# A change to a kernel

A Trainium2 kernel in raw Bass. Each change is traced through the code before it is run; then its result is given, and at the end why.

## The inputs

From the reference program:

~~~python
kernel_name = 'mk_sandwich_d1_jaxref_r8_69c598'
~~~

The reference program's inputs, by name, type and shape:

~~~text
L0_attn_x: float32 [1, 1024, 256]
L0_attn_W_dkv: float32 [256, 128]
L0_attn_W_dq: float32 [256, 128]
L0_attn_W_kr: float32 [256, 64]
L0_attn_W_qc: float32 [16, 128, 64]
L0_attn_W_qr: float32 [16, 128, 64]
L0_attn_W_uk: float32 [16, 128, 64]
L0_attn_W_uv: float32 [16, 128, 16]
L0_attn_W_o: float32 [256, 256]
L0_ffn_gate_W_packed: int32 [2048, 128]
L0_ffn_gate_scales: float32 [2048, 8]
L0_ffn_up_W_packed: int32 [2048, 128]
L0_ffn_up_scales: float32 [2048, 8]
L0_ffn_down_W_packed: int32 [256, 1024]
L0_ffn_down_scales: float32 [256, 64]
~~~

## The kernel

This version passes the check below. Parts that the changes do not touch are left out, as marked.

~~~python
import math
from contextlib import ExitStack
import numpy as np
import concourse.bass as bass
from concourse import mybir
F32 = mybir.dt.float32
F16 = mybir.dt.float16
BF16 = mybir.dt.bfloat16
I32 = mybir.dt.int32
ALU = mybir.AluOpType
ACT = mybir.ActivationFunctionType
AX = mybir.AxisListType
RMAX = bass.bass_isa.ReduceOp.max
T, E = 1024, 256
H, DKV, DC, DR, DH = 16, 128, 64, 64, 16
F = 2048
QB = 32
NB = T // 128
NT = F // 128
HG = 4
G = H // HG
U = NB * HG
EPS = 1e-5
GC = 0.7978845608028654
G3 = 0.044715
XS = 2.0 ** 11
# ... lines 27 to 31 left out
def layer_kernel(nc, x, w_dkv, w_dq, w_kr, w_qc, w_qr, w_uk, w_uv, w_o, gate_w, gate_s, up_w, up_s,
                 down_w, down_s, rope_cos, rope_sin, out):
    with ExitStack() as ctx:
        def sb(name, shape, dt=F32):
            return ctx.enter_context(nc.sbuf_tensor(name, shape, dt))
        def sem(name):
            return ctx.enter_context(nc.semaphore(name))
        X = sb("X", [128, NB, E])
# ... lines 40 to 46 left out
        QH = sb("QH", [128, 2, HG, T], F16)
        QL = sb("QL", [128, 2, HG, T], F16)
        KH = sb("KH", [128, 2, HG, T], F16)
        KL = sb("KL", [128, 2, HG, T], F16)
        PR = sb("PR", [128, 4, 512])
        PT = sb("PT", [128, 2, HG, NB, 128])
# ... lines 53 to 59 stand in the diff
        identb = sb("identb", [128, 128], BF16)
        maskb = sb("maskb", [128, 128], BF16)
        ones = sb("ones", [128, 128])
        st6 = sb("st6", [128, NB, 6])
        mv = sb("mv", [128, NB, 2])
        rs = sb("rs", [128, NB])
# ... lines 66 to 73 left out
        PS = ctx.enter_context(nc.psum_tensor("PS", [128, 8, 512], F32))
# ... lines 75 to 84 left out
        ot = OT[:, :, :].rearrange("p g t -> p (g t)")
        r_uv = ot[:, 3072:3328].rearrange("p (h c) -> p h c", h=H)
        KR2 = ot[:, 3328:3584].rearrange("p (k m) -> p k m", k=2)
        KR2S = ot[:, 3584:3840].rearrange("p (k m) -> p k m", k=2)
# ... lines 89 to 94 stand in the diff
        WUK = WP[:, 6144:8192].rearrange("p (s q c) -> p s q c", s=2, q=H // 2)
        WG = [q[:, 0, :, :].rearrange("p h t -> p (h t)").rearrange("p (k n) -> p k n", k=2)
# ... lines 97 to 99 left out
        WD = [WP[:, 4096 * s:4096 * (s + 1)].rearrange("p (n h) -> p n h", n=NT) for s in range(2)]
        X2 = pt[:, 0:2048].bitcast(F16).rearrange("p (s k t) -> p s k t", s=2, k=2)
# ... lines 102 to 107 left out
        YB = pr[:, 1024:2048].rearrange("p (a c) -> p a c", a=4)
        AT = STG[:, 0, :, :].rearrange("p a c -> p (a c)")[:, 0:1024].rearrange(
            "p (a k t) -> p a k t", a=4, k=2)
        XN2 = STG[:, 1, :, :].rearrange("p a c -> p (a c)")[:, 0:1024].rearrange(
            "p (a c) -> p a c", a=4)
        NF, NR = nrm[:, 0:6], nrm[:, 8:14]
        DEN, rD, ESC, NESC, CEPS = (nrm[:, i:i + 1] for i in (16, 17, 18, 19, 20))
        f_dq, f_dkv, f_kr, f_q, f_uk = (nrm[:, i:i + 1] for i in range(21, 26))
        tmp1, tmp2, tmp3 = (nrm[:, i:i + 1] for i in (27, 28, 29))
        GM, UM, GI, UI, K3, KT, KI = (SM[:, i, :] for i in range(7))
# ... lines 118 to 124 stand in the diff
        s_v = sem("s_v")
        s_pow = sem("s_pow")
# ... lines 127 to 135 left out
        s_krc = sem("s_krc")
# ... lines 137 to 141 left out
        s_vp = sem("s_vp")
# ... lines 143 to 157 left out
        s_bits = sem("s_bits")
        s_deq = sem("s_deq")
# ... lines 160 to 162 left out
        t_a, t_b, t_c, t_d = (sem(s) for s in ("t_a", "t_b", "t_c", "t_d"))
        t_n = sem("t_n")
        t_e = sem("t_e")
        t_st = sem("t_st")
        t_pw = sem("t_pw")
        t_y = sem("t_y")
        t_x = sem("t_x")
        t_xn = sem("t_xn")
        t_hi = sem("t_hi")
        t_lo = sem("t_lo")
        m_g, m_u, m_d = sem("m_g"), sem("m_u"), sem("m_d")
# ... lines 174 to 177 left out
        def bank(b, w=512):
            return PS[:, b, 0:w]
# ... lines 180 to 197 left out
        LEAD = {i: [m for m in range(U + HG) if (after(m % U) + (m // U) * U) == i]
                for i in range(-2, U)}
        SOON = {i: [m for m in range(U + HG)
                    if max(after(m % U) + (m // U) * U, m - 2) == i] for i in range(-2, U)}
# ... lines 202 to 224 stand in the diff
        def Q_PARTS(s):
            wq = WQ[:, s, :, :].rearrange("p (q e) c -> p q e c", e=2)
# ... lines 227 to 233 left out
            return [WUK[:, s, :, 64 - 64 * e:128 - 64 * e] for e in range(2)]
        uk_v = r_uk.rearrange("p (q e) c -> p q e c", e=2)
# ... lines 236 to 245 stand in the diff
            xv = x.rearrange("o (b p) e -> p (o b) e", p=128)
            for k in range(2):
                sp.dma_start(X[:, 4 * k:4 * k + 4, :], xv[:, 4 * k:4 * k + 4, :])\
                    .then_inc(ld_x[k], 16)
            sp.dma_start(r_kr, w_kr.rearrange("(k p) m -> p k m", p=128)).then_inc(ld_w, 16)
            sp.dma_start(r_uk, w_uk.rearrange("h p c -> p h c")).then_inc(ld_h, 16)
            sp.dma_start(r_uv, w_uv.rearrange("h p c -> p h c")).then_inc(ld_h, 16)
            sp.dma_start(CF, rope_cos[:, :]).then_inc(ld_rope, 16)
            sp.dma_start(SS[:, :], rope_sin[:, :]).then_inc(ld_rope, 16)
            sp.dma_start(CA[0:64, :], rope_cos[0:64, :]).then_inc(ld_rope, 16)
            sp.dma_start(CB[64:128, :], rope_cos[64:128, :]).then_inc(ld_rope, 16)
            sp.dma_start(WO[:, :, :], w_o.rearrange("(k p) e -> p k e", p=128)).then_inc(ld_wo, 16)
            for i, s in enumerate((gate_s, up_s)):
                sp.dma_start(SG[:, i, :].rearrange("p (n b) -> p n b", b=8),
                             s.rearrange("(n p) b -> p n b", p=128)).then_inc(ld_s, 16)
            sp.dma_start(SG[:, 2, :].rearrange("p (h b) -> p h b", h=2),
                         down_s.rearrange("(h p) b -> p h b", p=128)).then_inc(ld_s, 16)
# ... lines 263 to 277 stand in the diff
                             X[:, b, :]).then_inc(s_out, 16)
            sp.wait_ge(s_out, 16 * NB)
        @block.gpsimd
        def _(pool):
# ... lines 282 to 318 left out
            def rotate(g, m):
# ... lines 320 to 333 left out
                for e in range(2):
                    dst = QL[:, g % 2, 2 * pr + e, 512 * hf:512 * hf + 512]
                    if e == 0 and g >= 2 and m == 0:
                        pool.wait_ge(s_sc, U * (g - 1))
                    nc.gpsimd.tensor_tensor(dst, STG[:, n % 2, 1 + e, :],
                                            QH[:, g % 2, 2 * pr + e, 512 * hf:512 * hf + 512],
                                            ALU.subtract).then_inc(s_qlo, 1)
            def dequant(q):
                m, c = CHUNKS[q]
# ... lines 343 to 351 stand in the diff
                    sc = SG[:, 2, 64 * (c // 2) + 32 * (c % 2):64 * (c // 2) + 32 * (c % 2) + 32]
                nc.gpsimd.tensor_tensor(DQ[:, q % 2, :].rearrange("p (b k) -> p b k", k=QB), codes,
                                        sc.unsqueeze(2).broadcast_to([128, 32, QB]),
                                        ALU.mult).then_inc(s_deq, 1)
            for m in range(4):
# ... lines 357 to 393 stand in the diff
            act.dma_start(r_dkv, w_dkv.rearrange("(k p) m -> p k m", p=128)).then_inc(ld_w, 16)
# ... lines 395 to 428 left out
            for v in range(4):
                act.wait_ge(s_vp, v + 1)
# ... lines 431 to 434 left out
            def rope_copy(n):
                buf, hf, e, q, s = KCOPIES[n]
                act.wait_ge(s_plo, 5 + hf)
                r, cols = slice(64 * e, 64 * e + 64), slice(512 * hf, 512 * hf + 512)
                nc.scalar.activation((KH, KL)[s][r, buf, 2 * q + e, cols], KRS[r, s, cols],
                                     ACT.Copy).then_inc(s_krc, 1)
            def khi(g, j):
                pr, hf, _ = QJOBS[j]
                act.wait_ge(s_aux, aux_index(g, j) + 1)
                if g >= 2 and j == 0:
                    act.wait_ge(s_sc, U * (g - 1))
                for e, r in ((1, 0), (0, 64)):
                    nc.scalar.activation(KH[r:r + 64, g % 2, 2 * pr + e, 512 * hf:512 * hf + 512],
                                         PS[r:r + 64, jobbank(g, j), :], ACT.Copy,
                                         scale=1.0 / WS)\
                        .then_inc(s_ahi, 1)
            def whi(j):
                m, c, k = WJOBS[j]
                act.wait_ge(s_aux, 16 * G + j + 1)
                if j == 0:
                    act.wait_ge(s_sc, U * (G - 1))
                if m < 2:
                    nc.scalar.activation((WG, WU)[m][0][:, k, 512 * c:512 * c + 512], bank(7),
                                         ACT.Copy).then_inc(s_ahi, 1)
                else:
                    h, n0 = c // 2, 8 * (c % 2) + 4 * k
                    nc.scalar.activation(WD[0][:, n0:n0 + 4, 128 * h:128 * h + 128],
                                         bank(7).rearrange("p (n c) -> p n c", n=4), ACT.Copy)\
                        .then_inc(s_ahi, 1)
# ... lines 464 to 487 left out
            for n in range(8):
                rope_copy(n)
            for m in SOON[-2] + SOON[-1]:
                exps(m)
            for g in range(G):
# ... lines 493 to 521 stand in the diff
                act.wait_ge(m_g, k + 1)
                if k >= 2:
                    act.wait_ge(m_in, k - 1)
                nc.scalar.activation(sq[:, k % 2, :], bank(k % 2), ACT.Square,
# ... lines 526 to 529 left out
            for k in range(2 * NT):
# ... lines 531 to 534 left out
                if k + 1 < 2 * NT:
                    square(k + 1)
                act.wait_ge(m_it, k + 1)
                if k >= 3:
# ... lines 539 to 546 stand in the diff
                nc.tensor.matmul(out_, lhs[0], rhs[0], start=start, stop=False,
# ... lines 548 to 553 left out
            for hf in range(2):
                pe.wait_ge(s_xn, 4 * hf + 4)
                for k in range(2):
                    for b in range(4):
                        mm = nc.tensor.transpose(PS[:, 2 * hf + k, 128 * b:128 * b + 128],
                                                 XN[:, 4 * hf + b, 128 * k:128 * k + 128],
                                                 ident[:, :])
                    mm.then_inc(s_xtp, 1)
# ... lines 562 to 564 left out
            for j, (w, hf) in enumerate(setups):
# ... lines 566 to 573 left out
                for k in range(2):
                    mm = nc.tensor.matmul(bank(SETUP_BANKS[j]), w[:, k, :],
                                          xT[:, k, 512 * hf:512 * hf + 512],
                                          start=(k == 0), stop=(k == 1))
                mm.then_inc(s_pj, 1)
            pe.wait_ge(s_phi, 2)
            for v in range(4):
                pe.wait_ge(s_plo, 4)
                for a in range(2):
                    b = 2 * v + a
                    mm = nc.tensor.matmul(PS[:, VALUE_BANKS[v], 256 * a:256 * a + 256],
# ... lines 585 to 587 left out
                mm.then_inc(s_vp, 1)
            def qjob(g, j):
                pr, hf, kind = QJOBS[j]
                n = aux_index(g, j)
                o = bank(jobbank(g, j))
                if n == 8:
                    pe.wait_ge(s_plo, 6)
                if n >= 9:
                    pe.wait_ge(s_afr, n)
                q, cols = 2 * g + pr, slice(512 * hf, 512 * hf + 512)
                xd = (XD[:, 0, cols], XD[:, 1, cols])
                if kind == "S":
                    mm = split_mm(o, (WSW[:, 0, q, :], WSW[:, 1, q, :]), xd)
                elif kind == "K":
                    mm = split_mm(o, (WUK[:, 0, q, :], WUK[:, 1, q, :]),
                                  (CK[:, 0, cols], CK[:, 1, cols]))
                else:
                    h = 2 * q + (kind == "B")
                    mm = split_mm(o, (WQ[:, 0, h, :], WQ[:, 1, h, :]), xd)
                mm.then_inc(s_aux, 1)
            def wjob(j):
                m, c, k = WJOBS[j]
                q = j // 2
                pe.wait_ge(s_afr, 16 * G + j)
                pe.wait_ge(s_deq, q + 1)
                for a in range(4):
                    if m < 2:
                        src = DQ[:, q % 2, 256 * a + 128 * k:256 * a + 128 * k + 128]
                    else:
                        src = DQ[:, q % 2, 128 * (4 * k + a):128 * (4 * k + a) + 128]
                    mm = nc.tensor.transpose(PS[:, 7, 128 * a:128 * a + 128], src, ident[:, :])
                mm.then_inc(s_aux, 1)
            def scores(n):
# ... lines 621 to 634 left out
                if n in (0, SMALL, U):
                    pe.wait_ge(s_krc, {0: 8, SMALL: 16, U: 32}[n])
                qs = [q[:, g % 2, h, 128 * sb_:128 * sb_ + 128] for q in (QH, QL)]
                for c in range((w + 511) // 512):
# ... lines 639 to 641 left out
                    mm = split_mm(o, qs, ks, stop=not last)
                    if last:
                        mm = nc.tensor.matmul(o[:, o.shape[1] - 128:o.shape[1]], identb[:, :],
                                              maskb[:, :], start=False, stop=True)
                mm.then_inc(s_sc, 1)
            def transp(n):
# ... lines 648 to 650 left out
                for q in range(nbanks(i)):
# ... lines 652 to 654 left out
                    for a in range(min(4, sb_ + 1 - 4 * q)):
                        b = 4 * q + a
                        mm = nc.tensor.transpose(PS[:, 4 + k % 2, 128 * a:128 * a + 128],
                                                 slot(pr, n)[:, 128 * b:128 * b + 128],
                                                 ident[:, :])
                    mm.then_inc(s_tp, 1)
            def pv(g, sb_):
                u = g * NB + sb_
                pe.wait_ge(s_te, banks_before(g * U + HG * sb_ + HG))
                pe.wait_ge(s_ov, u + 1)
                for b in range(sb_ + 1):
                    for h in range(HG):
                        mm = nc.tensor.matmul(PS[32 * h:32 * h + DH + 1, 6, 0:128],
# ... lines 668 to 670 left out
                mm.then_inc(s_pv, 1)
# ... lines 672 to 675 left out
            for j in range(8):
# ... lines 677 to 682 left out
                qjob(0, j)
            for m in LEAD[-2] + LEAD[-1]:
                scores(m)
# ... lines 686 to 699 stand in the diff
            pe.wait_ge(ld_wo, 16)
            pe.wait_ge(s_ex, G * U)
            pe.wait_ge(s_te, banks_before(G * U))
# ... lines 703 to 741 stand in the diff
                tail(s)
            def down(k):
                c, n = divmod(k, NT)
                pe.wait_ge(m_hi, k + 1)
                pe.wait_ge(m_lo, k + 1)
                for a in range(4):
                    o = PS[:, 4 + 2 * c + a // 2, 256 * (a % 2):256 * (a % 2) + 256]
                    lh = [IH[:, k % 3, s, 128 * a:128 * a + 128] for s in range(2)]
# ... lines 750 to 757 stand in the diff
                if k < 2 * NT:
                    c, n = divmod(k, NT)
                    xs = [[X2[:, s, kc, 512 * c:512 * c + 512] for s in range(2)]
                          for kc in range(2)]
                    for w, b0, done in ((WG, 0, m_g), (WU, 2, m_u)):
                        if k >= 2:
                            pe.wait_ge(m_h if b0 == 0 else m_it, k - 1)
                        for kc in range(2):
                            mm = split_mm(bank(b0 + k % 2),
                                          [w[s][:, kc, 128 * n:128 * n + 128] for s in range(2)],
                                          xs[kc], start=(kc == 0), stop=(kc == 1))
# ... lines 769 to 776 stand in the diff
            def link(ins):
                chain[0] += 1
                ins.then_inc(s_v, 1)
                dve.wait_ge(s_v, chain[0])
            V_ = nc.vector
            for k in range(2):
# ... lines 783 to 789 left out
                V_.tensor_scalar(rs[:, 4 * k:4 * k + 4], mv[:, 4 * k:4 * k + 4, 1], EPS, None,
                                 ALU.add).then_inc(s_st, 1)
            for k in range(2):
                dve.wait_ge(s_pow, k + 1)
                for b in range(4 * k, 4 * k + 4):
                    V_.tensor_scalar(XN[:, b, :], X[:, b, :], mv[:, b, 0:1], rs[:, b:b + 1],
                                     ALU.subtract, ALU.mult).then_inc(s_xn, 1)
# ... lines 797 to 822 left out
            V_.tensor_scalar(f_uk, rD, n_dkv, WS, ALU.mult, ALU.mult).then_inc(s_wf, 1)
            dve.wait_ge(s_wf, 1)
            def rope_key(hf):
                cols = slice(512 * hf, 512 * hf + 512)
# ... lines 827 to 837 left out
                V_.tensor_tensor(lo, a, hi, ALU.subtract).then_inc(s_plo, 1)
            for hf in range(2):
                cols = slice(512 * hf, 512 * hf + 512)
# ... lines 841 to 846 left out
                if hf == 0:
                    dve.wait_ge(s_uhi, 2)
                    for lo, hi, src in zip(UK_PARTS(1), UK_PARTS(0), UK_SRC):
                        V_.scalar_tensor_tensor(out=lo, in0=src, scalar=f_uk, in1=hi,
                                                op0=ALU.mult, op1=ALU.subtract).then_inc(s_ulo, 1)
                    dve.wait_ge(s_whi, 6)
                    for lo, hi, src in zip(Q_PARTS(1), Q_PARTS(0), Q_SRC):
                        V_.scalar_tensor_tensor(out=lo, in0=src, scalar=f_q, in1=hi,
                                                op0=ALU.mult, op1=ALU.subtract).then_inc(s_wlo, 1)
            rope_key(0)
            def qwork(g, j):
                pr, hf, kind = QJOBS[j]
                n, m = aux_index(g, j), 4 * g + j // 4
                cols = slice(512 * hf, 512 * hf + 512)
                dve.wait_ge(s_aux, n + 1)
                if kind == "K":
                    dve.wait_ge(s_ahi, 2 * (m + 1))
                    for e, r in ((1, 0), (0, 64)):
                        i = V_.scalar_tensor_tensor(
                            out=KL[r:r + 64, g % 2, 2 * pr + e, cols],
                            in0=PS[r:r + 64, jobbank(g, j), :],
                            scalar=1.0 / WS, in1=KH[r:r + 64, g % 2, 2 * pr + e, cols],
                            op0=ALU.mult, op1=ALU.subtract)
                    i.then_inc(s_afr, 1)
                    return
                k = "SAB".index(kind)
                if k == 1 and m >= 2:
                    dve.wait_ge(s_qlo, 2 * (m - 1))
                tab = (SS, CA, CB)[k]
                V_.tensor_tensor(STG[:, m % 2, k, :], bank(jobbank(g, j)), tab[:, cols], ALU.mult)\
                    .then_inc(s_afr, 1)
            def qhi(g, m):
                n = 4 * g + m
                hf, pr = divmod(m, 2)
                if g >= 2 and m == 0:
                    dve.wait_ge(s_sc, U * (g - 1))
                dve.wait_ge(s_rot, 2 * (n + 1))
                for e in range(2):
                    V_.tensor_copy(QH[:, g % 2, 2 * pr + e, 512 * hf:512 * hf + 512],
                                   STG[:, n % 2, 1 + e, :]).then_inc(s_qhi, 1)
            def maxima(n):
# ... lines 888 to 895 left out
                V_.tensor_scalar(nb[:, n % 8:n % 8 + 1], mx[:, n % 4:n % 4 + 1], NESC, None,
                                 ALU.mult).then_inc(s_nb, 1)
# ... lines 898 to 916 left out
            def scale_factors():
# ... lines 918 to 926 left out
                link(V_.tensor_scalar(SG[:, 2, :], SG[:, 2, :], gx[:, 10:11], FS * CODE, ALU.mult,
                                      ALU.mult))
                link(V_.tensor_scalar(K3, GM, math.sqrt(G3) / (XS * FS), None, ALU.mult))
                link(V_.tensor_scalar(KT, GM, GC / (XS * FS), None, ALU.mult))
                link(V_.tensor_tensor(KI, GM, UM, ALU.mult))
                link(V_.tensor_scalar(tmp1, gx[:, 8:9], gx[:, 9:10], None, ALU.mult))
# ... lines 933 to 950 stand in the diff
                if m < 2:
                    cols = slice(512 * c, 512 * c + 512)
                    w = (WG, WU)[m]
                    V_.tensor_tensor(w[1][:, k, cols], bank(7), w[0][:, k, cols], ALU.subtract)\
                        .then_inc(s_afr, 1)
                else:
                    h, n0 = c // 2, 8 * (c % 2) + 4 * k
                    V_.tensor_tensor(WD[1][:, n0:n0 + 4, 128 * h:128 * h + 128],
                                     bank(7).rearrange("p (n c) -> p n c", n=4),
                                     WD[0][:, n0:n0 + 4, 128 * h:128 * h + 128],
                                     ALU.subtract).then_inc(s_afr, 1)
# ... lines 962 to 973 left out
            V_.memset(bank(6), 0.0).then_inc(s_ov, 1)
# ... lines 975 to 995 stand in the diff
            def norm_stats(src, b, eps, done):
                link(V_.bn_stats(st6[:, b, :], src))
# ... lines 998 to 1008 stand in the diff
                    V_.tensor_tensor(AN[:, b % 4, :].rearrange("p (h c) -> p h c", c=DH),
# ... lines 1010 to 1046 stand in the diff
                n = k % NT
                dve.wait_ge(m_sq, k + 1)
                V_.scalar_tensor_tensor(out=inn[:, k % 2, :], in0=sq[:, k % 2, :], scalar=1.0,
                                        in1=bank(k % 2), op0=ALU.add, op1=ALU.mult)\
# ... lines 1051 to 1057 left out
                if k >= 2:
                    dve.wait_ge(m_lo, k - 1)
# ... lines 1060 to 1076 stand in the diff
def _rope_constants():
    half = DR // 2
# ... lines 1079 to 1100 left out
~~~

## The check

Each version is built for the chip and then run in the instruction-level simulator with its race detector on. The run must end, and the outputs must be finite and agree with the reference within bounds. A version can fail by a data race, a semaphore race, a deadlock, NaN or inf, wrong values, a read of memory that it has not written, or a refusal by the build. The simulator fills memory that was never written with NaN and refuses most reads of bytes that still belong to an earlier tile.

## Change 1, to the kernel above

~~~diff
--- before.py
+++ after.py
@@ -53,7 +53,7 @@
         OT = sb("OT", [128, G, T])
         STG = sb("STG", [128, 2, 3, 512])
         WO = sb("WO", [128, 2, E])
-        RAW = sb("RAW", [128, 2, 512], I32)
+        RAW = sb("RAW", [128, 3, 512], I32)
         BITS = sb("BITS", [128, 512], I32)
         DQ = sb("DQ", [128, 2, 1024])
         ident = sb("ident", [128, 128])
@@ -89,6 +89,8 @@
         XN = PR[:, :, :].rearrange("p a (b c) -> p (a b) c", c=E)
         pr = PR[:, :, :].rearrange("p a c -> p (a c)")
         junk = STG[:, :, :, :].rearrange("p a b c -> p (a b c)")
+        CODES = [OT[:, G - 1, 512 * a:512 * a + 512].bitcast(I32) for a in range(2)] +\
+            [RAW[:, a, :] for a in range(3)]
         KRS = DQ[:, 1, :].bitcast(F16).rearrange("p (s t) -> p s t", s=2)
         WQ = WP[:, 0:4096].rearrange("p (s h c) -> p s h c", s=2, h=H)
         WSW = WP[:, 4096:6144].rearrange("p (s q c) -> p s q c", s=2, q=H // 2)
@@ -118,7 +120,7 @@
         ld_x = [sem("ld_x0"), sem("ld_x1")]
         ld_w, ld_h, ld_rope, ld_wo, ld_s = (sem(s) for s in (
             "ld_w", "ld_h", "ld_rope", "ld_wo", "ld_s"))
-        ld_raw = [sem("ld_raw0"), sem("ld_raw1")]
+        ld_raw = [sem(f"ld_raw{a}") for a in range(5)]
         s_const = sem("s_const")
         s_sq = sem("s_sq")
         s_nsum = sem("s_nsum")
@@ -202,23 +204,51 @@
         QJOBS = [(pr, hf, kind) for hf in range(2) for pr in range(HG // 2) for kind in "KABS"]
         CHUNKS = [(m, c) for m in range(2) for c in range(4)] + [(2, c) for c in range(4)]
         WJOBS = [(m, c, k) for m, c in CHUNKS for k in range(2)]
-        JOBS = [{j: (g, 8 + j) for j in range(8)} | {12 + 2 * j: (g + 1, j) for j in range(8)}
-                for g in range(G)]
-        JOBS[0] = {1 + j: (0, 8 + j) for j in range(8)} | {12 + 2 * j: (1, j) for j in range(8)}
-        JOBS[G - 2] = {j: (G - 2, 8 + j) for j in range(8)} |\
-            {9 + 2 * j: (G - 1, j) for j in range(12)}
-        JOBS[G - 1] = {j: (G - 1, 12 + j) for j in range(4)}
-        HIS = [{6: (g, 2), 10: (g, 3), 22: (g + 1, 0), 28: (g + 1, 1)} for g in range(G)]
-        HIS[G - 2] = {6: (G - 2, 2), 10: (G - 2, 3), 18: (G - 1, 0), 26: (G - 1, 1)}
-        HIS[G - 1] = {2: (G - 1, 2), 6: (G - 1, 3)}
-        wjob_at = [5, 6] + list(range(9, 31))
-        spread_at = [1, 4] + [2 * q + 5 for q in range(2, 12)]
+        JOB_STEPS = [[1 + j for j in range(8)] + [12 + 2 * j for j in range(8)],
+                     [j for j in range(8)] + [12 + 2 * j for j in range(8)],
+                     [j for j in range(8)] + [9 + 2 * j for j in range(12)],
+                     [j for j in range(4)]]
+        HI_STEPS = [[6, 10, 22, 28], [6, 10, 22, 28], [6, 10, 18, 26], [2, 6]]
+        WJOB_STEPS = list(range(4, 28))
+        SPREAD_STEPS = [(1, 23), (1, 29), (2, 21), (2, 25), (2, 29)] +\
+            [(G - 1, 2 * q - 1) for q in range(5, 12)]
+        SCALE_STEPS = [(0, 13), (1, 20)]
+        JOB_AT = dict(zip([(g, i) for g in range(G) for i in JOB_STEPS[g]],
+                          [divmod(n, 16) for n in range(8, 16 * G)]))
+        HI_AT = dict(zip([(g, i) for g in range(G) for i in HI_STEPS[g]],
+                         [divmod(n, 4) for n in range(2, 4 * G)]))
+        WJOB_AT = {(G - 1, i): j for j, i in enumerate(WJOB_STEPS)}
+        def chunk_slot(q):
+            return (q, 0) if q < 5 else (2 + (q - 2) % 3, (q - 2) // 3)
         def aux_index(g, j):
             return 16 * g + j
         def jobbank(g, j):
             return FIRST_BANKS[j] if (g, j) < (0, 8) else 7
-        TAIL = NB + 9
-        HALF_DONE = NB // 2 + 8
+        STAGES = ["heads", "back", "project", "stats", "norm", "stats2", "norm2", "columns", "split"]
+        HALF = NB // 2
+        HALF_DONE = HALF + len(STAGES) - 1
+        TAIL_AT = {(st, b): b + lag for lag, st in enumerate(STAGES) for b in range(HALF)}
+        for b in range(HALF):
+            for st, first, pace in (("heads", 0, 2), ("back", 1, 2), ("project", 2, 2),
+                                    ("stats", 2, 2), ("norm", 3, 2), ("stats2", 4, 2),
+                                    ("norm2", 5, 2), ("columns", 9, 1), ("split", 10, 1)):
+                TAIL_AT[st, HALF + b] = HALF_DONE + first + pace * b
+            TAIL_AT["stats3", b] = HALF_DONE + NT + 3 + 2 * b
+            TAIL_AT["norm3", b] = HALF_DONE + NT + 4 + 2 * b
+        TAIL_DO = {}
+        for (st, b), step in TAIL_AT.items():
+            TAIL_DO[st, step] = b
+        LAST = [(st, c) for b in range(HALF, NB + 1) for st, c in (("stats3", b), ("norm3", b - 1))
+                if HALF <= c < NB]
+        STATS = [(st, TAIL_DO[st, step]) for step in range(HALF_DONE + 2 * NT)
+                 for st in ("stats", "stats2", "stats3") if (st, step) in TAIL_DO] +\
+            [x for x in LAST if x[0] == "stats3"]
+        assert max(TAIL_AT.values()) < HALF_DONE + 2 * NT
+        assert all(TAIL_AT["split", b] < HALF_DONE + NT for b in range(NB))
+        def tail_bank(st, b):
+            if b < HALF:
+                return {"heads": 0, "back": 2, "project": 4, "columns": 6}[st] + b % 2
+            return {"heads": 6, "back": 6, "project": 7, "columns": 6 + b % 2}[st]
         SETUP_BANKS = [4, 5, 3, 0, 1, 2, 6, 7]
         VALUE_BANKS = [4, 5, 3, 0]
         FIRST_BANKS = [1, 0, 4, 5, 3, 2, 4, 5]
@@ -236,10 +266,8 @@
         UK_SRC = [uk_v[:, :, e, :] for e in range(2)]
         KCOPIES = [(buf, hf, e, q, s) for buf in range(2) for hf in range(2) for q in range(2)
                    for e in range(2) for s in range(2)]
-        STATS = [(which, s - lag) for s in range(TAIL) for which, lag in (("pow1", 3), ("pow2", 5))
-                 if 0 <= s - lag < NB]
-        def t_count(which, b):
-            return STATS.index((which, b)) + 1
+        def t_count(st, b):
+            return STATS.index((st, b)) + 1
         block = ctx.enter_context(nc.Block())
         @block.sync
         def _(sp):
@@ -263,15 +291,17 @@
             gw = gate_w.rearrange("(n p) w -> p n w", p=128)
             uw = up_w.rearrange("(n p) w -> p n w", p=128)
             dw = down_w.rearrange("(h p) w -> p h w", p=128)
+            sp.wait_ge(s_vp, 4)
             for q, (m, c) in enumerate(CHUNKS):
-                if q >= 2:
-                    sp.wait_ge(s_bits, q - 1)
+                a, before = chunk_slot(q)
+                if q >= 5:
+                    sp.wait_ge(s_deq, q - 2)
                 if m < 2:
-                    sp.dma_start(RAW[:, q % 2, :].rearrange("p (n w) -> p n w", n=4),
-                                 (gw, uw)[m][:, 4 * c:4 * c + 4, :]).then_inc(ld_raw[q % 2], 16)
+                    sp.dma_start(CODES[a].rearrange("p (n w) -> p n w", n=4),
+                                 (gw, uw)[m][:, 4 * c:4 * c + 4, :]).then_inc(ld_raw[a], 16)
                 else:
-                    sp.dma_start(RAW[:, q % 2, :], dw[:, c // 2, 512 * (c % 2):512 * (c % 2 + 1)]
-                                 ).then_inc(ld_raw[q % 2], 16)
+                    sp.dma_start(CODES[a], dw[:, c // 2, 512 * (c % 2):512 * (c % 2 + 1)])\
+                        .then_inc(ld_raw[a], 16)
             for b in range(NB):
                 sp.wait_ge(t_x, NB + b + 1)
                 sp.dma_start(out.rearrange("o (b p) e -> p (o b) e", p=128)[:, b, :],
@@ -343,9 +373,11 @@
                 pool.wait_ge(s_bits, q + 1)
                 if q == 0:
                     pool.wait_ge(s_sf, 1)
+                if q == 1:
+                    pool.wait_ge(s_krc, len(KCOPIES))
                 if q >= 2:
                     pool.wait_ge(s_aux, 16 * G + 2 * (q - 1))
-                codes = BITS[:, :].bitcast(F16).rearrange("p (b k) -> p b k", k=QB)
+                codes = CODES[chunk_slot(q)[0]].bitcast(F16).rearrange("p (b k) -> p b k", k=QB)
                 if m < 2:
                     sc = SG[:, m, 32 * c:32 * c + 32]
                 else:
@@ -357,37 +389,43 @@
                 rotate(0, m)
             pool.wait_ge(s_sm, 1)
             nc.gpsimd.partition_all_reduce(gx[:, 4:7], gx[:, 0:3], 128, RMAX).then_inc(s_gm, 1)
-            for n in range(4, 4 * G - 1):
+            for n in range(4, 4 * G):
+                if n == 4 * (G - 1):
+                    dequant(0)
+                    dequant(1)
                 rotate(n // 4, n % 4)
-            dequant(0)
-            rotate(G - 1, 3)
-            for q in range(1, 12):
+            for q in range(2, 12):
                 dequant(q)
-            def rstd(b, count):
-                pool.wait_ge(t_st, count)
+            def rstd(st, b):
+                pool.wait_ge(t_st, t_count(st, b))
                 nc.gpsimd.tensor_tensor(rs[:, b:b + 1], rs[:, b:b + 1], powc[:, 0, 0:1],
                                         ALU.pow).then_inc(t_pw, 1)
-            for s in range(TAIL):
-                if 0 <= s - 3 < NB:
-                    rstd(s - 3, t_count("pow1", s - 3))
-                if 0 <= s - 4 < NB:
-                    b = s - 4
-                    pool.wait_ge(t_y, b + 1)
-                    nc.gpsimd.tensor_tensor(X[:, b, :], X[:, b, :], YB[:, b % 4, :], ALU.add)\
-                        .then_inc(t_x, 1)
-                if 0 <= s - 5 < NB:
-                    rstd(s - 5, t_count("pow2", s - 5))
+            def residual(b, n):
+                pool.wait_ge(t_y, n + 1)
+                nc.gpsimd.tensor_tensor(X[:, b, :], X[:, b, :], YB[:, b % 4, :], ALU.add)\
+                    .then_inc(t_x, 1)
+            def tail(s):
+                if ("norm", s) in TAIL_DO:
+                    residual(TAIL_DO["norm", s], TAIL_DO["norm", s])
+                if ("norm3", s) in TAIL_DO:
+                    residual(TAIL_DO["norm3", s], NB + TAIL_DO["norm3", s])
+                for st in ("stats", "stats2", "stats3"):
+                    if (st, s) in TAIL_DO:
+                        rstd(st, TAIL_DO[st, s])
+            for s in range(HALF_DONE):
+                tail(s)
             for k in range(2 * NT):
                 pool.wait_ge(m_hi, k + 1)
                 if k >= 3:
                     pool.wait_ge(m_d, k - 2)
                 nc.gpsimd.tensor_tensor(IH[:, k % 3, 1, :], itr[:, k % 2, :], IH[:, k % 3, 0, :],
                                         ALU.subtract).then_inc(m_lo, 1)
-            for b in range(NB):
-                rstd(b, 2 * NB + b + 1)
-                pool.wait_ge(t_y, NB + b + 1)
-                nc.gpsimd.tensor_tensor(X[:, b, :], X[:, b, :], YB[:, b % 4, :], ALU.add)\
-                    .then_inc(t_x, 1)
+                tail(HALF_DONE + k)
+            for st, b in LAST:
+                if st == "stats3":
+                    rstd(st, b)
+                else:
+                    residual(b, NB + b)
         @block.scalar
         def _(act):
             act.dma_start(r_dq, w_dq.rearrange("(k p) m -> p k m", p=128)).then_inc(ld_w, 16)
@@ -493,29 +531,31 @@
                 for i in range(U):
                     n = g * U + i
                     evac(n)
-                    if i in JOBS[g] and QJOBS[JOBS[g][i][1]][2] == "K":
-                        khi(*JOBS[g][i])
-                    if g == 0 and 8 + i < len(KCOPIES):
-                        rope_copy(8 + i)
-                    if g == G - 1 and i in wjob_at:
-                        whi(wjob_at.index(i))
                     for m in SOON[i]:
                         if g * U + m < G * U:
                             exps(g * U + m)
+                    if (g, i) in JOB_AT and QJOBS[JOB_AT[g, i][1]][2] == "K":
+                        khi(*JOB_AT[g, i])
+                    if g == 0 and 8 + i < len(KCOPIES):
+                        rope_copy(8 + i)
+                    if (g, i) in WJOB_AT:
+                        whi(WJOB_AT[g, i])
             def tail(s):
-                if 0 <= s - 1 < NB:
-                    b = s - 1
+                if ("back", s) in TAIL_DO:
+                    b = TAIL_DO["back", s]
                     act.wait_ge(t_b, b + 1)
                     if b >= 4:
                         act.wait_ge(t_c, b - 3)
                     nc.scalar.activation(AT[:, b % 4, :, :],
-                                         bank(2 + b % 2, 256).rearrange("p (k t) -> p k t", k=2),
+                                         bank(tail_bank("back", b), 256)
+                                         .rearrange("p (k t) -> p k t", k=2),
                                          ACT.Copy).then_inc(t_e, 1)
-                if 0 <= s - 7 < NB:
-                    b = s - 7
+                if ("columns", s) in TAIL_DO:
+                    b = TAIL_DO["columns", s]
                     act.wait_ge(t_d, b + 1)
                     nc.scalar.activation(X2[:, 0, :, 128 * b:128 * b + 128],
-                                         bank(6 + b % 2, 256).rearrange("p (k t) -> p k t", k=2),
+                                         bank(tail_bank("columns", b), 256)
+                                         .rearrange("p (k t) -> p k t", k=2),
                                          ACT.Copy, scale=XS).then_inc(t_hi, 1)
             def square(k):
                 n = k % NT
@@ -539,8 +579,7 @@
                     act.wait_ge(m_d, k - 2)
                 nc.scalar.activation(IH[:, k % 3, 0, :], itr[:, k % 2, :], ACT.Copy)\
                     .then_inc(m_hi, 1)
-                if HALF_DONE + k < TAIL:
-                    tail(HALF_DONE + k)
+                tail(HALF_DONE + k)
         @block.tensor
         def _(pe):
             def split_mm(out_, lhs, rhs, start=True, stop=True, check=True):
@@ -686,14 +725,14 @@
             for g in range(G):
                 for i in range(U):
                     n = g * U + i
-                    if i in JOBS[g]:
-                        qjob(*JOBS[g][i])
-                    if g == G - 1 and i in wjob_at:
-                        wjob(wjob_at.index(i))
                     transp(n)
                     for m in LEAD[i]:
                         if g * U + m < G * U:
                             scores(g * U + m)
+                    if (g, i) in JOB_AT:
+                        qjob(*JOB_AT[g, i])
+                    if (g, i) in WJOB_AT:
+                        wjob(WJOB_AT[g, i])
                     if i % HG == 0 and i > 0:
                         pv(g, i // HG - 1)
                 pv(g, NB - 1)
@@ -703,39 +742,47 @@
             pe.wait_ge(s_afr, 16 * G + 24)
             pe.wait_ge(s_ov, G * NB + 1)
             def tail(s):
-                if s < NB:
-                    b = s
-                    if b >= 2:
+                if ("heads", s) in TAIL_DO:
+                    b = TAIL_DO["heads", s]
+                    if b >= HALF:
+                        pe.wait_ge(t_e, b)
+                    elif b >= 2:
                         pe.wait_ge(t_n, b - 1)
                     for g in range(G):
-                        mm = nc.tensor.transpose(PS[:, b % 2, 128 * g:128 * g + 128],
+                        mm = nc.tensor.transpose(PS[:, tail_bank("heads", b),
+                                                    128 * g:128 * g + 128],
                                                  OT[:, g, 128 * b:128 * b + 128], ident[:, :])
                     mm.then_inc(t_a, 1)
-                if 0 <= s - 1 < NB:
-                    b = s - 1
+                if ("back", s) in TAIL_DO:
+                    b = TAIL_DO["back", s]
                     pe.wait_ge(t_n, b + 1)
-                    if b >= 2:
+                    if b in (2, 3):
                         pe.wait_ge(t_e, b - 1)
                     for k in range(2):
-                        mm = nc.tensor.transpose(PS[:, 2 + b % 2, 128 * k:128 * k + 128],
+                        mm = nc.tensor.transpose(PS[:, tail_bank("back", b),
+                                                    128 * k:128 * k + 128],
                                                  AN[:, b % 4, 128 * k:128 * k + 128], ident[:, :])
                     mm.then_inc(t_b, 1)
-                if 0 <= s - 2 < NB:
-                    b = s - 2
+                if ("project", s) in TAIL_DO:
+                    b = TAIL_DO["project", s]
                     pe.wait_ge(t_e, b + 1)
-                    if b >= 2:
+                    if b >= HALF:
+                        pe.wait_ge(t_y, b)
+                    elif b >= 2:
                         pe.wait_ge(t_y, b - 1)
                     for k in range(2):
-                        mm = nc.tensor.matmul(bank(4 + b % 2, 256), AT[:, b % 4, k, :], WO[:, k, :],
+                        mm = nc.tensor.matmul(bank(tail_bank("project", b), 256),
+                                              AT[:, b % 4, k, :], WO[:, k, :],
                                               start=(k == 0), stop=(k == 1))
                     mm.then_inc(t_c, 1)
-                if 0 <= s - 7 < NB:
-                    b = s - 7
+                if ("columns", s) in TAIL_DO:
+                    b = TAIL_DO["columns", s]
                     pe.wait_ge(t_xn, b + 1)
                     if b >= 2:
                         pe.wait_ge(t_lo, b - 1)
                     for k in range(2):
-                        mm = nc.tensor.transpose(PS[:, 6 + b % 2, 128 * k:128 * k + 128],
+                        mm = nc.tensor.transpose(PS[:, tail_bank("columns", b),
+                                                    128 * k:128 * k + 128],
                                                  XN2[:, b % 4, 128 * k:128 * k + 128], ident[:, :])
                     mm.then_inc(t_d, 1)
             for s in range(HALF_DONE):
@@ -750,8 +797,7 @@
                     mm = split_mm(o, lh, [WD[s][:, n, :] for s in range(2)],
                                   start=(n == 0 and a % 2 == 0), stop=(n == NT - 1), check=False)
                 mm.then_inc(m_d, 1)
-            pe.wait_ge(t_lo, NB // 2)
-            pe.wait_ge(t_y, NB)
+            pe.wait_ge(t_lo, HALF)
             for k in range(2 * NT + 2):
                 if k == NT:
                     pe.wait_ge(t_lo, NB)
@@ -769,8 +815,7 @@
                         mm.then_inc(done, 1)
                 if k >= 2:
                     down(k - 2)
-                if HALF_DONE + k < TAIL:
-                    tail(HALF_DONE + k)
+                tail(HALF_DONE + k)
         @block.vector
         def _(dve):
             chain = [0]
@@ -933,18 +978,21 @@
                 link(V_.tensor_scalar(KI, KI, tmp1, 0.5 * IS / (XS * FS) ** 2, ALU.mult, ALU.mult))
                 link(V_.tensor_scalar(tmp2, tmp1, gx[:, 10:11], IS * FS, ALU.mult, ALU.mult))
                 V_.tensor_scalar(CEPS, tmp2, tmp2, EPS, ALU.mult, ALU.mult).then_inc(s_sf, 1)
-            def spread(q):
-                y, t = RAW[:, q % 2, :], BITS[:, :]
-                dve.wait_ge(ld_raw[q % 2], 16 * (q // 2 + 1))
-                link(V_.scalar_tensor_tensor(out=y, in0=y, scalar=12, in1=y,
-                                             op0=ALU.logical_shift_left, op1=ALU.bitwise_or))
-                if q >= 1:
-                    dve.wait_ge(s_deq, q)
-                link(V_.tensor_scalar(t, y, 0x00070007, 9, ALU.bitwise_and,
-                                      ALU.logical_shift_left))
-                link(V_.tensor_scalar(y, y, 0x00080008, 12, ALU.bitwise_and,
-                                      ALU.logical_shift_left))
-                V_.tensor_tensor(t, t, y, ALU.bitwise_or).then_inc(s_bits, 1)
+            def spread(q, part):
+                a, before = chunk_slot(q)
+                y, t = CODES[a], BITS[:, :]
+                if part == 0:
+                    dve.wait_ge(ld_raw[a], 16 * (before + 1))
+                    link(V_.scalar_tensor_tensor(out=y, in0=y, scalar=12, in1=y,
+                                                 op0=ALU.logical_shift_left, op1=ALU.bitwise_or))
+                    if q >= 1:
+                        dve.wait_ge(s_bits, q)
+                    link(V_.tensor_scalar(t, y, 0x00070007, 9, ALU.bitwise_and,
+                                          ALU.logical_shift_left))
+                else:
+                    link(V_.tensor_scalar(y, y, 0x00080008, 12, ALU.bitwise_and,
+                                          ALU.logical_shift_left))
+                    V_.tensor_tensor(y, t, y, ALU.bitwise_or).then_inc(s_bits, 1)
             def wlo(j):
                 m, c, k = WJOBS[j]
                 dve.wait_ge(s_ahi, 8 * G + j + 1)
@@ -975,21 +1023,23 @@
             for g in range(G):
                 for i in range(U):
                     n = g * U + i
-                    if i in JOBS[g]:
-                        qwork(*JOBS[g][i])
-                    if i in HIS[g]:
-                        qhi(*HIS[g][i])
-                    if g == G - 1 and i in wjob_at:
-                        wlo(wjob_at.index(i))
-                    if (g, i) == (0, 13):
+                    before = divmod(n - 1, U)
+                    if before in JOB_AT:
+                        qwork(*JOB_AT[before])
+                    if (g, i) in HI_AT:
+                        qhi(*HI_AT[g, i])
+                    if before in WJOB_AT:
+                        wlo(WJOB_AT[before])
+                    if (g, i) == SCALE_STEPS[0]:
                         scale_maxima()
-                    if (g, i) == (1, 20):
+                    if (g, i) == SCALE_STEPS[1]:
                         scale_factors()
                     for m in SOON[i]:
                         if g * U + m < G * U:
                             maxima(g * U + m)
-                    if g == G - 1 and i in spread_at:
-                        spread(spread_at.index(i))
+                    for part in range(2):
+                        if (g, i - part) in SPREAD_STEPS:
+                            spread(SPREAD_STEPS.index((g, i - part)), part)
                     if i % HG == 0 and i > 0:
                         take_out(g * NB + i // HG - 1)
                 take_out(g * NB + NB - 1)
@@ -998,11 +1048,47 @@
                 link(V_.bn_aggr(mv[:, b, :], st6[:, b, :]))
                 V_.tensor_scalar(rs[:, b:b + 1], mv[:, b, 1:2], eps, None, ALU.add)\
                     .then_inc(done, 1)
+            def mlp_out(b):
+                return PS[:, 4 + b // 2, 256 * (b % 2):256 * (b % 2) + 256]
+            def last_stats(b):
+                dve.wait_ge(m_d, NT * (b // HALF + 1))
+                norm_stats(mlp_out(b), b, CEPS, t_st)
+            def last_norm(b):
+                dve.wait_ge(t_pw, t_count("stats3", b))
+                dve.wait_ge(t_x, NB + b - 3)
+                V_.tensor_scalar(YB[:, b % 4, :], mlp_out(b), mv[:, b, 0:1], rs[:, b:b + 1],
+                                 ALU.subtract, ALU.mult).then_inc(t_y, 1)
             def tail(s):
-                if s < NB:
-                    b = s
+                if ("norm", s) in TAIL_DO:
+                    b = TAIL_DO["norm", s]
+                    dve.wait_ge(t_pw, t_count("stats", b))
+                    if b >= 4:
+                        dve.wait_ge(t_x, b - 3)
+                    V_.tensor_scalar(YB[:, b % 4, :], bank(tail_bank("project", b), 256),
+                                     mv[:, b, 0:1], rs[:, b:b + 1], ALU.subtract, ALU.mult)\
+                        .then_inc(t_y, 1)
+                if ("norm2", s) in TAIL_DO:
+                    b = TAIL_DO["norm2", s]
+                    dve.wait_ge(t_pw, t_count("stats2", b))
+                    if b >= 4:
+                        dve.wait_ge(t_d, b - 3)
+                    V_.tensor_scalar(XN2[:, b % 4, :], X[:, b, :], mv[:, b, 0:1],
+                                     rs[:, b:b + 1], ALU.subtract, ALU.mult).then_inc(t_xn, 1)
+                if ("norm3", s) in TAIL_DO:
+                    last_norm(TAIL_DO["norm3", s])
+                if ("split", s) in TAIL_DO:
+                    b = TAIL_DO["split", s]
+                    dve.wait_ge(t_hi, b + 1)
+                    cols = slice(128 * b, 128 * b + 128)
+                    V_.scalar_tensor_tensor(
+                        out=X2[:, 1, :, cols],
+                        in0=bank(tail_bank("columns", b), 256)
+                        .rearrange("p (k t) -> p k t", k=2), scalar=XS,
+                        in1=X2[:, 0, :, cols], op0=ALU.mult, op1=ALU.subtract).then_inc(t_lo, 1)
+                if ("heads", s) in TAIL_DO:
+                    b = TAIL_DO["heads", s]
                     dve.wait_ge(t_a, b + 1)
-                    t = bank(b % 2).rearrange("p (h c) -> p h c", c=32)
+                    t = bank(tail_bank("heads", b)).rearrange("p (h c) -> p h c", c=32)
                     link(V_.reciprocal(rc[:, b % 2, :], t[:, :, DH]))
                     if b >= 4:
                         dve.wait_ge(t_b, b - 3)
@@ -1010,37 +1096,16 @@
                                      t[:, :, 0:DH],
                                      rc[:, b % 2, :].unsqueeze(2).broadcast_to([128, H, DH]),
                                      ALU.mult).then_inc(t_n, 1)
-                if 0 <= s - 3 < NB:
-                    b = s - 3
+                if ("stats", s) in TAIL_DO:
+                    b = TAIL_DO["stats", s]
                     dve.wait_ge(t_c, b + 1)
-                    norm_stats(bank(4 + b % 2, 256), b, EPS, t_st)
-                if 0 <= s - 4 < NB:
-                    b = s - 4
-                    dve.wait_ge(t_pw, t_count("pow1", b))
-                    if b >= 4:
-                        dve.wait_ge(t_x, b - 3)
-                    V_.tensor_scalar(YB[:, b % 4, :], bank(4 + b % 2, 256), mv[:, b, 0:1],
-                                     rs[:, b:b + 1], ALU.subtract, ALU.mult).then_inc(t_y, 1)
-                if 0 <= s - 5 < NB:
-                    b = s - 5
+                    norm_stats(bank(tail_bank("project", b), 256), b, EPS, t_st)
+                if ("stats2", s) in TAIL_DO:
+                    b = TAIL_DO["stats2", s]
                     dve.wait_ge(t_x, b + 1)
-                    dve.wait_ge(t_y, b + 1)
                     norm_stats(X[:, b, :], b, EPS, t_st)
-                if 0 <= s - 6 < NB:
-                    b = s - 6
-                    dve.wait_ge(t_pw, t_count("pow2", b))
-                    if b >= 4:
-                        dve.wait_ge(t_d, b - 3)
-                    V_.tensor_scalar(XN2[:, b % 4, :], X[:, b, :], mv[:, b, 0:1],
-                                     rs[:, b:b + 1], ALU.subtract, ALU.mult).then_inc(t_xn, 1)
-                if 0 <= s - 8 < NB:
-                    b = s - 8
-                    dve.wait_ge(t_hi, b + 1)
-                    cols = slice(128 * b, 128 * b + 128)
-                    V_.scalar_tensor_tensor(
-                        out=X2[:, 1, :, cols],
-                        in0=bank(6 + b % 2, 256).rearrange("p (k t) -> p k t", k=2), scalar=XS,
-                        in1=X2[:, 0, :, cols], op0=ALU.mult, op1=ALU.subtract).then_inc(t_lo, 1)
+                if ("stats3", s) in TAIL_DO:
+                    last_stats(TAIL_DO["stats3", s])
             for s in range(HALF_DONE):
                 tail(s)
             for k in range(2 * NT):
@@ -1060,17 +1125,9 @@
                 V_.scalar_tensor_tensor(out=itr[:, k % 2, :], in0=hg[:, k % 2, :],
                                         scalar=KI[:, n:n + 1], in1=bank(2 + k % 2), op0=ALU.mult,
                                         op1=ALU.mult).then_inc(m_it, 1)
-                if HALF_DONE + k < TAIL:
-                    tail(HALF_DONE + k)
-            for b in range(NB):
-                o = PS[:, 4 + b // 2, 256 * (b % 2):256 * (b % 2) + 256]
-                dve.wait_ge(m_d, NT * (b // 4 + 1))
-                norm_stats(o, b, CEPS, t_st)
-                dve.wait_ge(t_pw, 2 * NB + b + 1)
-                if b >= 4:
-                    dve.wait_ge(t_x, NB + b - 3)
-                V_.tensor_scalar(YB[:, b % 4, :], o, mv[:, b, 0:1], rs[:, b:b + 1], ALU.subtract,
-                                 ALU.mult).then_inc(t_y, 1)
+                tail(HALF_DONE + k)
+            for st, b in LAST:
+                (last_stats if st == "stats3" else last_norm)(b)
 _INS = ["L0_attn_x", "L0_attn_W_dkv", "L0_attn_W_dq", "L0_attn_W_kr", "L0_attn_W_qc", "L0_attn_W_qr",
         "L0_attn_W_uk", "L0_attn_W_uv", "L0_attn_W_o", "L0_ffn_gate_W_packed", "L0_ffn_gate_scales",
         "L0_ffn_up_W_packed", "L0_ffn_up_scales", "L0_ffn_down_W_packed", "L0_ffn_down_scales"]
~~~

### Trace

1. The hunks in order.
 - `RAW` grows from 2 to 3 slots, 2048 bytes per partition. `CODES` adds five int32 views, two of them over `OT[:, G - 1, 0:1024]`.
 - `ld_raw` becomes five semaphores.
 - Job tables become `JOB_AT`, `HI_AT`, `WJOB_AT`, `SPREAD_STEPS` and `chunk_slot`. The tail becomes `TAIL_AT`/`TAIL_DO` with `tail_bank`.
 - SP: waits `s_vp`, loads into `CODES`, waits `s_deq`.
 - Pool: dequant reads `CODES`, chunks 0 and 1 precede group 3's rotates, and tail steps move inside the MLP loop.
 - ACT and PE: jobs follow exps/scores; the tail takes new banks; `pe.wait_ge(t_y, NB)` goes.
 - DVE: `spread` in two parts, `qwork`/`wlo` one step later, tail reordered, `stats3`/`norm3` added.

2. Does a load overwrite a live code slot? `chunk_slot` gives 0..4 for q=0..4, then q=5 gives (2,1), q=8 (2,2), q=11 (2,3). For q=5 SP waits `s_deq` >= 3, so dequant(2), slot 2's last reader, is complete. For q=11 it waits 9, dequant(8). `spread` waits `ld_raw[2]` at 16, 32, 48, 64. Each semaphore has one load in flight at a time, as the Trainium skill's DMA page asks. Closed.

3. Do slots 0 and 1 collide with other users of `OT[:, 3]`? `r_uv`, `KR2` and `KR2S` occupy 3072:3840. The setup and value matmuls precede `s_vp` = 4 on PE, and the skill's tensor page states that matmuls complete in program order. At the other end, group 3's take_out writes there from (3,4). Pool runs dequant(0), dequant(1), then rotate(3,0); DVE's qhi(3,0) at (2,18) waits `s_rot` >= 26, which follows both dequants. Closed for printed users. The aliases in lines 97-99 and 102-107 are left out.

4. Who writes the dequant operand? `V_.tensor_tensor(y, t, y, ...)` writes `CODES[a]` and increments `s_bits`; dequant waits `s_bits` >= q+1. `BITS` is reused only after `s_bits` >= q, when the previous OR is complete. `DQ[:, 1]` aliases `KRS`, and `s_krc` >= 32 covers its last copy. Closed.

5. Can the attention schedule deadlock? JOB_STEPS holds 16+16+20+4 = 56 steps, matching n = 8..63. First trip: before = (-1,31), no job. Job (2,31) is (3,11); its qwork runs at (3,0), qhi(3,2) at (3,2). Last: (3,15) at PE step 3, qwork at 4, qhi at 6. wjob(0) is at step 4 and wlo(0) at 5; wjob(1) at PE step 5 waits for it, and DVE step 5 does not wait on PE's wjob(1). spread(5) at (3,9) needs dequant(2), which needs wjob(1) at PE step 5. spread(11) at 21 needs dequant(8), which needs wjob(13) at 17. No cycle in the printed lines.

6. Tail arithmetic: `HALF_DONE` = 4+9-1 = 12.
 - First half, b=0..3: heads at b, split at 8..11.
 - Second half, b=4..7: heads 12,14,16,18; back 13,15,17,19; project and stats 14,16,18,20; norm 15,17,19,21; stats2 16..22; norm2 17,19,21,23; columns 21,22,23,24; split 22..25.
 - stats3 at 31..37 and norm3 at 32..38 for b=0..3; LAST handles b=4..7.
 - Step 12+k sits in loop trip k, after that trip's MLP work.
 The maximum, 38, is below 44, and split's maximum, 25, is below 28.

7. MLP against tail banks: gate uses 0/1, up 2/3, down 4/5 for c=0 and 6/7 for c=1. Before the loop `pe.wait_ge(t_lo, HALF)` covers first-half readers of 0..7, since split(3) follows norm(3) on DVE. Down c=1 starts at trip 18, after `t_lo` >= 8 at trip 16. Closed.

8. Bank 6 in the second half: heads(b) waits `t_e` >= b, so back(b-1) is evacuated; back(b) waits `t_n` >= b+1, so DVE has read the heads. columns(4) at step 21 follows project(7), which waited `t_e` >= 8. Closed.

9. Bank 7 in the second half: project(b) waits `t_y` >= b, the norm that read bank 7 before. After project(7) at step 20, bank 7 is read by stats(7), DVE step 20, and norm(7), DVE step 21. The next writer is columns(5), PE step 22, with `6 + b % 2` = 7. Is it held until norm(7) has read? Its waits are `pe.wait_ge(t_xn, b + 1)` = 6 and `pe.wait_ge(t_lo, b - 1)` = 4. norm2(5) is at DVE step 19 and split(3) at step 11. Both precede stats(7).

10. Could the MLP chain supply the order? PE step 22 is trip k=10. Gate and up wait `m_h` and `m_it` >= 9, so DVE's `itr` for trip 8. DVE runs that before its own tail(20), where stats(7) sits. down(8) waits `m_hi` >= 9 and `m_lo` >= 9: ACT and Pool trip 8, both issued before their tail(20); square(9) before ACT's `m_hi` needs `m_in` >= 8 only. columns(4) at trip 9 asks `t_xn` >= 5 and `t_lo` >= 3. None of these follows norm(7), nor even stats(7). The `t_y` that norm(7) increments (count 8) is awaited by Pool's residual(7), not by PE here; the removed `pe.wait_ge(t_y, NB)` formerly supplied exactly count 8. So columns(5) may write bank 7 while or before DVE reads project(7) there. The skill's PSUM page says a TensorE write and a VectorE read in one bank and quadrant raise a collision, with no stall.

11. Is the next one similar? columns(7), bank 7, waits `t_xn` >= 8, norm2(7) at step 23, after norm(7). columns(6) uses bank 6 and waits `t_lo` >= 5. Both closed; the gap is columns(5) alone.

12. Remaining buffers: AN waits `t_b` b-3, AT `t_c` b-3, YB `t_x` b-3 and for norm3 `t_x` NB+b-3, XN2 `t_d` b-3. `STATS` order matches DVE and Pool order within a step (stats, stats2, stats3). The dropped `t_y` wait in stats2 is implied by `t_x`. Whether MLP scratch aliases AN or OT is in lines left out, and the SBUF total cannot be formed.

13. Weighing: the code slots and schedule hold on the printed lines. The unordered pair on bank 7, columns(5) on PE against stats(7)/norm(7) on DVE, has no chain of waits on any path. If DVE lagged, values would be wrong too, but an ordering check meets the race first. The expected result is a data race.

Verdict before the run: it fails with a data race (chance of passing: 13 in 100).

### Result

The version failed with a data race.

~~~text
PsumBankConflict: PSUM bank conflict (core 0): PE WRITE(PS) and the earlier DVE READ(PS) both use PSUM bank 7, partitions 0-31, and nothing orders them: the earlier instruction is DVE instruction #679 and engine PE is only synchronized with DVE instructions through #669.
Prior Instruction I-7144 : DVE TensorScalarPtr wait:S[t_x]>=4 out=[dt.float32@PR_set+1792:[[2048, 128], [1, 256]]] in=[dt.float32@PS_set+3584:[[4096, 128], [1, 256]], dt.float32@mv_set+14:[[16, 128], [1, 1]], dt.float32@rs_set+7:[[8, 128], [1, 1]]] op0=AluOpType.subtract reverse0=False op1=AluOpType.mult reverse1=False apply_transpose=False is_tensor_scalar_addr=False is_scalar_tensor_tensor=False is_tensor_tensor_scan=False negate_second_output=False  update:S[t_y]++1
Current Instruction I-5040 :  PE Matmult wait:S[t_lo]>=4 out=[dt.float32@PS_set+3584:[[4096, 128], [1, 128]]] in=[dt.float32@ident_set:[[128, 128], [1, 128]], dt.float32@STG_set+1792:[[3072, 128], [1, 128]]] start_tensor_calc=True stop_tensor_calc=True is_transpose=True tile_size=(128, 128) tile_position=(0, 0) 
~~~

## Trying a fix

Steps 9 and 10 found it. I-7144, DVE #679, is norm(7): `mv_set+14`, `rs_set+7`. I-5040 is columns(5): `STG_set+1792`, `t_lo` >= 4. PE knows DVE only through #669. Bank 7 needs `t_y` >= 8 there; columns(4), (6) and (7) are covered.

~~~diff
--- before.py
+++ after.py
@@ -779,4 +779,6 @@
                     b = TAIL_DO["columns", s]
                     pe.wait_ge(t_xn, b + 1)
+                    if b == HALF + 1:
+                        pe.wait_ge(t_y, NB)
                     if b >= 2:
                         pe.wait_ge(t_lo, b - 1)
~~~

The eighth `t_y` follows norm(7), and stats(7) precedes it on DVE, so columns(5) writes bank 7 after both reads. Norm(7) is in DVE trip 9 and needs only PE work before trip 10's tail, so no cycle appears. Later `t_y` increments come from DVE in order after the counted ones. The remaining risk is a hidden fault in `stats3`, `norm3` or `LAST`, whose scratch aliases rest on left-out lines. Chance of passing: 85 in 100.

The patched version passed the check.

The pass confirms the ordering fault and its cure. The new wait orders columns(5) after norm(7), on which the fault rested, and adds no other wait; the patched version was not run on a chip. It gives up only the freedom of PE to run columns(5), and what follows it in PE's queue, ahead of norm(7). The printed lines show no other place on bank 7 to mend.

## Why change 1 failed

The rule comes from the message: two engines on one bank and quadrant need an order. Before the change, `project` used banks 4 and 5 and `columns` 6 and 7, so `t_lo` covered the readers of `columns`.

A run on the chip could go wrong too: by the PSUM page of step 10, such an overlap is not arbitrated and corrupts reads. If DVE lagged, the transpose would overwrite project(7).

The trace in hindsight. The forecast was right, by the real cause. Steps 9 and 10 decided it: they name columns(5) against norm(7) on bank 7 and go through the other waits.

Step 9 is too broad in "project(b) waits `t_y` >= b, the norm that read bank 7 before": for b=4 that count is norm(3), which read bank 5, and bank 7's earlier reader, split(3), is covered by `pe.wait_ge(t_lo, HALF)`. The verdict does not rest on it.

Another slip, in step 10: "needs `m_in` >= 8 only". `square(9)` also waits `m_g` >= 10, but that is a count PE itself produces, so it gives PE no order after norm(7).

Step 3 rested on left-out `rotate` and `take_out` lines, and step 5 on left-out score and maxima waits. The patched version keeps both schedules and passed, so the simulator found no fault there.

To carry over. When a retimed pipeline moves two stages onto one PSUM bank, list each bank's readers and writers in step order, and check that every next writer on another engine is ordered after each earlier reader. The wait may stand at the writer or at an earlier instruction of its engine. Its count may come from the reader, from a later compute instruction of the reader's engine, or through a chain of waits that starts there.
